# A change to a kernel

A Trainium2 kernel in Tile for eight cores. Each change is traced through the code before it is run; then its result is given, and at the end why.

## The inputs

From the reference program:

~~~python
kernel_name = 'mk_audio_tower_d1_tok_audfeat1024_r4_acee5c'
~~~

The reference program's inputs, by name, type and shape, before any split over the cores:

~~~text
x: bfloat16 [128, 125, 256]
L0_tok_Wv: bfloat16 [256, 256]
L0_tok_bv: bfloat16 [256]
L0_tok_Wo: bfloat16 [256, 256]
L0_tok_bo: bfloat16 [256]
L0_tok_decay_w: bfloat16 [32]
L0_attn_log_dt: bfloat16 [256]
L0_attn_log_A_real: bfloat16 [256, 32]
L0_attn_A_imag: bfloat16 [256, 32]
L0_attn_C: bfloat16 [256, 32, 2]
L0_attn_D: bfloat16 [256]
L0_ffn_rW1: bfloat16 [256, 1024]
L0_ffn_rb1: bfloat16 [1024]
L0_ffn_rW2: bfloat16 [1024, 1024]
L0_ffn_rb2: bfloat16 [1024]
L0_ffn_rW3: bfloat16 [1024, 8]
L0_ffn_rb3: bfloat16 [8]
L0_ffn_eW1: bfloat16 [8, 256, 1024]
L0_ffn_eb1: bfloat16 [8, 1024]
L0_ffn_eW2: bfloat16 [8, 1024, 256]
L0_ffn_eb2: bfloat16 [8, 256]
~~~

## The kernel

This version passes the check below.

~~~python
import math
from contextlib import ExitStack
import numpy as np
import concourse.bass as bass
from concourse import mybir
from concourse.libnrt import PhysicalAddress, get_dma_mask_from_physical, logical_to_physical_core_id
F32 = mybir.dt.float32
F16 = mybir.dt.float16
BF16 = mybir.dt.bfloat16
ALU = mybir.AluOpType
ACT = mybir.ActivationFunctionType
AX = mybir.AxisListType
T_IN = 125
T = 126
D = 256
NB = 16
E = 8
CAP = 19
H = 1024
GB = 4
NG = NB // GB
GT = GB * T
SL = E * CAP
MAGIC = 12582912.0
TWO_PI = 6.2831850
KSC = 512.0
def input_shard_spec():
    ax = ("core_a", "core_b", "hbm")
    return {
        "x": (ax, None, None),
        "L0_attn_log_dt": (ax,),
        "L0_attn_log_A_real": (ax, None),
        "L0_attn_A_imag": (ax, None),
        "L0_attn_C": (ax, None, None),
        "L0_attn_D": (ax,),
    }
ENG = 8
def _route(arm):
    rank = arm.logical % 8
    first = arm.logical - rank
    phys = [logical_to_physical_core_id(first + r, arm.node_id_4, trn_type="TRN2") for r in (rank, 0)]
    free = get_dma_mask_from_physical(phys[0], phys[1])
    mine = [e for e in range(16) if free >> e & 1][:ENG]
    assert len(mine) == ENG
    pa = PhysicalAddress.from_phys(phys[1])
    return rank, pa, sum(1 << e for e in mine)
def _consts():
    f = np.arange(T) + 0.5
    ang = 2 * np.pi * np.outer(np.arange(T), f) / (2 * T)
    fc, fs = np.cos(ang), -np.sin(ang)
    c16 = np.zeros((128, 2 * 128 + 5 * T), np.float16)
    c16[:, 0:128] = np.eye(128)
    c16[:T, 128:128 + T] = np.triu(np.ones((T, T)), 1)
    c16[:T, 256:] = np.concatenate([fc, fs, fc.T, fs.T, -fc.T], axis=1)
    cf = np.zeros((128, 32 + 128), np.float32)
    cf[:, 0:19] = np.arange(CAP) - 1000.0
    cf[:, 19] = -0.5
    cf[:, 20] = math.pi / 2
    for q in range(4):
        cf[32 * q:32 * q + 32, 24 + q] = 1.0
    cf[:, 32:] = np.arange(128)
    return c16, cf
def kernel(tc, ins, outs):
    nc = tc.nc
    out = outs[0]
    import ml_dtypes
    bf = ml_dtypes.bfloat16
    c16_np, cf_np = _consts()
    c_f16 = nc.inline_tensor(c16_np, name="c_f16")
    c_bf = nc.inline_tensor(np.eye(128).astype(bf), name="c_bf")
    c_f = nc.inline_tensor(cf_np, name="c_f")
    c_z = nc.inline_tensor(np.zeros((256,), bf), name="c_z")
    x = ins["x"]
    g_ = lambda k: ins["L0_" + k]
    V = nc.vector
    mult, add, sub = ALU.mult, ALU.add, ALU.subtract
    with (
        tc.sbuf_pool(name="cst", bufs=1) as cp,
        tc.sbuf_pool(name="wrk", bufs=2) as wp,
        tc.psum_pool(name="ps", bufs=1) as pp,
        tc.tile_pool(name="dr", bufs=1, space=bass.MemoryType.DRAM) as dp,
        ExitStack() as late_stack,
    ):
        ph_stack = ExitStack()
        ph = ph_stack.enter_context(tc.sbuf_pool(name="ph", bufs=1))
        def se_ps(shape, dt=F32, name="se"):
            return pp.tile(shape, dt, name=name, tag="se", bufs=4)
        def mm_ps(shape, dt=F32, name="mm"):
            return pp.tile(shape, dt, name=name, tag="mm", bufs=3)
        def tp_ps(shape, dt, name="tp"):
            return pp.tile(shape, dt, name=name, tag="tp", bufs=1)
        ld = nc.sync.dma_start
        la = ph.tile([128, 8], BF16, name="la")
        ldt = ph.tile([128, 32], BF16, name="ldt")
        ai = ph.tile([128, 8], BF16, name="ai")
        cc_ = ph.tile([128, 8, 2], BF16, name="cc_")
        cfs = cp.tile([128, 32 + 128], F32, name="cfs")
        wbuf = dp.tile([288], BF16, name="wbuf")
        wb = wbuf[:]
        w_in = g_("tok_decay_w")
        flat = lambda k, off, dims: bass.AP(g_(k), off, dims)
        zs = c_z[0:125]
        wo = ph.tile([128, 2, D], BF16, name="wo")
        wv = ph.tile([128, 2, D], BF16, name="wv")
        idb = cp.tile([128, 128], BF16, name="idb")
        wt = cp.tile([T_IN, T], BF16, name="wt")
        wtr = ph.tile([T_IN, T], BF16, name="wtr")
        x_sb = ph.tile([T_IN, NB, D], BF16, name="x_sb")
        c16 = cp.tile([128, 256 + 5 * T], F16, name="c16")
        idh = c16[:, 0:128]
        ustr = c16[:, 128:256]
        dft = [c16[:T, 256 + i * T:256 + (i + 1) * T] for i in range(5)]
        rows = ph.tile([1, 640], BF16, name="rows")
        bvc = ph.tile([128, 2], BF16, name="bvc")
        brow = ph.tile([96, 128], BF16, name="brow")
        ld(ldt[:], flat("attn_log_dt", 0, [[0, 128], [1, 32]]))
        nc.scalar.dma_start(la[:], flat("attn_log_A_real", 0, [[1, 128], [128, 8]]))
        ld(cfs[:], c_f[:, :])
        nc.scalar.dma_start(ai[:], flat("attn_A_imag", 0, [[1, 128], [128, 8]]))
        ld(bass.AP(wb.tensor, wb.offset, [[157, 2], [1, 125]]), bass.AP(zs.tensor, 0, [[125, 2], [1, 125]]))
        ld(wbuf[125:157], w_in[:])
        ld(idb[:], c_bf[:, :])
        ld(wo[:], g_("tok_Wo")[:, :].rearrange("(a p) k -> p a k", p=128))
        ld(wv[:], g_("tok_Wv")[:, :].rearrange("(a p) d -> p a d", p=128))
        ld(x_sb[:, 0:GB], x[0:GB].rearrange("b t d -> t b d"))
        ld(cc_[:], flat("attn_C", 0, [[2, 128], [256, 8], [1, 2]]))
        ld(wtr[:], bass.AP(wb.tensor, wb.offset + 32, [[1, T_IN], [1, T]]))
        ld(c16[:], c_f16[:, :])
        ld(rows[:, 0:256], g_("tok_bo")[:].unsqueeze(0))
        ld(rows[:, 512:544], w_in[:].unsqueeze(0))
        ld(bvc[:], g_("tok_bv")[:].rearrange("(a p) -> p a", p=128))
        ld(rows[:, 256:288], g_("attn_D")[:].unsqueeze(0))
        for g in range(1, NG):
            ld(x_sb[:, g * GB:(g + 1) * GB], x[g * GB:(g + 1) * GB].rearrange("b t d -> t b d"))
        ld(rows[:, 544:552], g_("ffn_rb3")[:].unsqueeze(0))
        ld(brow[0:8], g_("ffn_rb1")[:].rearrange("(m p) -> m p", p=128))
        ld(brow[8:16], g_("ffn_rb2")[:].rearrange("(m p) -> m p", p=128))
        ld(brow[16:80], g_("ffn_eb1")[:, :].rearrange("e (m p) -> (e m) p", p=128))
        ld(brow[80:96], g_("ffn_eb2")[:, :].rearrange("e (m p) -> (e m) p", p=128))
        rw1 = cp.tile([128, 2, H], BF16, name="rw1")
        ld(rw1[:], g_("ffn_rW1")[:, :].rearrange("(k p) h -> p k h", p=128))
        rw2 = cp.tile([128, 8, H], BF16, name="rw2")
        rw3 = cp.tile([128, 8, E], BF16, name="rw3")
        ew1 = cp.tile([128, E, 2, H], BF16, name="ew1")
        ew2 = cp.tile([128, E, 8, D], BF16, name="ew2")
        def load_big():
            V.tensor_copy(rw2[0:1, 0, 0:1], ksl[0:1, 0:1])
            for k in range(8):
                ld(rw2[:, k], g_("ffn_rW2")[k * 128:(k + 1) * 128, :])
            ld(rw3[:], g_("ffn_rW3")[:, :].rearrange("(k p) e -> p k e", p=128))
            for e in range(E):
                ld(ew1[:, e], g_("ffn_eW1")[e].rearrange("(k p) h -> p k h", p=128))
                ld(ew2[:, e], g_("ffn_eW2")[e].rearrange("(k p) d -> p k d", p=128))
        ones = cp.tile([1, 128], F16, name="ones")
        V.memset(ones[:], 1.0)
        wz = ph.tile([128, 512], F16, name="wz")
        V.memset(wz[:], 0.0)
        wps = se_ps([128, 512], name="wps")
        for _ in range(4):
            nc.tensor.matmul(wps[:], lhsT=wz[:, 0:128], rhs=wz[:], start=True, stop=True)
        G = nc.gpsimd
        for _ in range(10):
            nc.tensor.matmul(wps[:], lhsT=wz[:, 0:128], rhs=wz[:], start=True, stop=True)
        sp = ph.tile([128, 28, 8], F32, name="sp")
        dt4 = ph.tile([128, 8, 4], F32, name="dt4")
        cnt = [0]
        def S():
            cnt[0] += 1
            return sp[:, cnt[0] - 1]
        dt, eA, na, b, th, tau = S(), S(), S(), S(), S(), S()
        with tc.manual_schedule(engines={mybir.EngineType.Activation}):
            nc.scalar.activation(dt4[:].rearrange("p h q -> p (h q)"), ldt[:], ACT.Exp)
            nc.scalar.activation(eA, la[:], ACT.Exp)
            mq = cfs[:, 24:28].unsqueeze(1).to_broadcast([128, 8, 4])
            V.tensor_tensor(dt4[:], dt4[:], mq, mult)
            V.tensor_reduce(dt, dt4[:], AX.X, add)
            V.scalar_tensor_tensor(th, ai[:], 1.0 / (2 * math.pi), dt, mult, mult)
            V.scalar_tensor_tensor(na, eA, -1.0, dt, mult, mult)
            BIG = [128, 8, 128]
            lg_ = cfs[:, 32:160].unsqueeze(1).to_broadcast(BIG)
            bt = lambda nm, d=F32: ph.tile(BIG, d, name=nm)
            th_b, rr = bt("th_b"), bt("rr")
            fr, ab = th_b, rr
            en, cs, sn = bt("en", F16), bt("cs", F16), bt("sn", F16)
            vr, vi = cs, sn
            V.tensor_tensor(th_b[:], th.unsqueeze(2).to_broadcast(BIG), lg_, mult)
            nc.scalar.activation(tau, na, ACT.Tanh, scale=-0.5)
            for hh in range(8):
                nc.scalar.activation(en[:, hh], cfs[:, 32:160], ACT.Exp, scale=na[:, hh:hh + 1])
            fr1, s1, sb_ = S(), S(), S()
            V.tensor_scalar(fr1, th, MAGIC, MAGIC, add, sub)
            V.tensor_scalar(rr[:], th_b[:], MAGIC, MAGIC, add, sub)
            V.tensor_tensor(fr1, th, fr1, sub)
            V.tensor_tensor(fr[:], th_b[:], rr[:], sub)
            woT = ph.tile([128, 2, D], BF16, name="woT")
            wtp = tp_ps([128, 2, D], BF16)
            for a in range(2):
                for k in range(2):
                    nc.tensor.transpose(wtp[:, k, a * 128:(a + 1) * 128], wo[:, a, k * 128:(k + 1) * 128], idb[:])
            nc.scalar.copy(woT[:], wtp[:])
            V.tensor_scalar(ab[:].bitcast(mybir.dt.int32), fr[:].bitcast(mybir.dt.int32), 0x7FFFFFFF, None, ALU.bitwise_and)
            wr0 = wtr[:]
            G.tensor_copy(wt[:], bass.AP(wr0.tensor, wr0.offset + T - 1, [list(wr0.ap[0]), [-1, T]]))
            wcp = mm_ps([128, 2, D], name="wcp")
            for dch in range(2):
                for k in range(2):
                    nc.tensor.matmul(
                        wcp[:, dch], lhsT=wv[:, k, dch * 128:(dch + 1) * 128], rhs=woT[:, k],
                        start=(k == 0), stop=(k == 1),
                    )
            wct = ph.tile([128, 2, D], F16, name="wct")
            bcp = mm_ps([1, D], name="bcp")
            for k in range(2):
                nc.tensor.matmul(bcp[:], lhsT=bvc[:, k:k + 1], rhs=woT[:, k], start=(k == 0), stop=(k == 1))
            nc.scalar.copy(wct[:], wcp[:])
            nc.scalar.activation(s1, fr1, ACT.Sin, scale=TWO_PI / 2)
            nc.scalar.activation(sb_, fr1, ACT.Sin, scale=TWO_PI)
            nc.scalar.activation(sn[:], fr[:], ACT.Sin, scale=TWO_PI)
            nc.scalar.activation(cs[:], ab[:], ACT.Sin, scale=-TWO_PI, bias=cfs[:, 20:21])
        em, ee, zr, zi, t1, t2, t3, t4, den = S(), S(), S(), S(), S(), S(), S(), S(), S()
        cr, ci, wr_, wi_, CR, CI = S(), S(), S(), S(), S(), S()
        V.tensor_scalar(t1, tau, 1.0, None, add)
        V.reciprocal(t1, t1)
        V.scalar_tensor_tensor(em, tau, -2.0, t1, mult, mult)
        V.tensor_scalar(ee, em, 1.0, None, add)
        V.tensor_tensor(den, eA, eA, mult)
        V.tensor_tensor(t3, ai[:], ai[:], mult)
        V.tensor_tensor(den, den, t3, add)
        V.reciprocal(den, den)
        V.tensor_scalar(den, den, 2.0 * KSC, None, mult)
        V.tensor_tensor(cr, cc_[:, :, 0], den, mult)
        V.tensor_tensor(ci, cc_[:, :, 1], den, mult)
        V.tensor_tensor(t2, s1, s1, mult)
        V.tensor_tensor(t2, t2, ee, mult)
        V.scalar_tensor_tensor(zr, t2, -2.0, em, mult, add)
        V.tensor_tensor(zi, ee, sb_, mult)
        V.tensor_tensor(t1, zi, ai[:], mult)
        V.tensor_tensor(t2, zr, eA, mult)
        V.tensor_tensor(wr_, t1, t2, sub)
        V.tensor_tensor(t3, zi, eA, mult)
        V.tensor_tensor(t4, zr, ai[:], mult)
        V.scalar_tensor_tensor(wi_, t3, -1.0, t4, mult, sub)
        V.tensor_tensor(t1, cr, wr_, mult)
        V.tensor_tensor(t2, ci, wi_, mult)
        V.tensor_tensor(CR, t1, t2, sub)
        V.tensor_tensor(t3, cr, wi_, mult)
        V.tensor_tensor(t4, ci, wr_, mult)
        V.scalar_tensor_tensor(CI, t3, -1.0, t4, mult, sub)
        crb = ph.tile([128, 8, 4], F16, name="crb")
        cib = ph.tile([128, 8, 4], F16, name="cib")
        V.tensor_tensor(crb[:], CR.unsqueeze(2).to_broadcast([128, 8, 4]), mq, mult)
        V.tensor_tensor(cib[:], CI.unsqueeze(2).to_broadcast([128, 8, 4]), mq, mult)
        sw = ph.tile([1, 1], F32, name="sw")
        V.tensor_reduce(sw[:], rows[:, 512:544], AX.X, add)
        bc = ph.tile([1, D], F16, name="bc")
        V.scalar_tensor_tensor(bc[:], bcp[:], sw[:], rows[:, 0:256], mult, add)
        for _ in range(8):
            nc.tensor.matmul(wps[:], lhsT=wz[:, 0:128], rhs=wz[:], start=True, stop=True)
        bcbp = mm_ps([T, D], name="bcbp")
        nc.tensor.matmul(bcbp[:], lhsT=ones[:, :T], rhs=bc[:], start=True, stop=True)
        bcb = ph.tile([T, D], F32, name="bcb")
        nc.scalar.copy(bcb[:], bcbp[:])
        V.tensor_tensor(vi[:], en[:], sn[:], mult)
        V.tensor_tensor(vr[:], en[:], cs[:], mult)
        ksl = ph.tile([T, 64], F16, name="ksl")
        ksa = ph.tile([T, 8, 64], F16, name="ksa")
        ks = ph.tile([T, 2, D], F16, name="ks")
        def k_spectrum():
            ktp = mm_ps([128, 32], name="ktp")
            for hh in range(8):
                o = ktp[:, 4 * hh:4 * hh + 4]
                nc.tensor.matmul(o, lhsT=vr[:, hh], rhs=crb[:, hh], start=True, stop=False)
                nc.tensor.matmul(o, lhsT=vi[:, hh], rhs=cib[:, hh], start=False, stop=True)
            kts = ph.tile([T, 32], F16, name="kts")
            V.tensor_scalar(kts[:], ktp[:T], 1.0 / KSC, None, mult)
            V.scalar_tensor_tensor(kts[0:1], ktp[0:1], 1.0 / KSC, rows[:, 256:288], mult, add)
            khp = mm_ps([T, 2, 32], name="khp")
            for c in range(2):
                nc.tensor.matmul(khp[:, c], lhsT=dft[c], rhs=kts[:], start=True, stop=True)
            V.tensor_scalar(ksl[:], khp[:].rearrange("p c h -> p (c h)"), 1.0 / T, None, mult)
            with tc.collective(replica_groups=[list(range(8))], shared_outs=[ksa[:]], sems=1) as cc:
                cc.remote_dma_broadcast_einops(ksa[:], ksl[:], remote_sem=cc.sems[0], repeat="R p f -> S p R f")
                cc.wait_inc(cc.sems[0], 16, acquire=[ksa[:]])
        def ks_merge():
            V.tensor_copy(ks[:].rearrange("p c (r h) -> p c r h", r=8), ksa[:].rearrange("p r (c h) -> p c r h", c=2))
        bia = cp.tile([128, 96], F32, name="bia")
        nb1 = cp.tile([128, E, 8], F32, name="nb1")
        b1h = cp.tile([128, E, 8], F16, name="b1h")
        rb3 = cp.tile([1, GB, E], F16, name="rb3")
        def biases():
            btp = tp_ps([128, 96], BF16)
            nc.tensor.transpose(btp[:], brow[:], idb[:96, :96])
            nc.scalar.copy(bia[:], btp[:])
            G.tensor_scalar(nb1[:].rearrange("p e m -> p (e m)"), bia[:, 16:80], -1.0, None, mult)
            G.tensor_copy(b1h[:].rearrange("p e m -> p (e m)"), bia[:, 16:80])
            G.tensor_copy(rb3[:], rows[:, 544:552].unsqueeze(1).to_broadcast([1, GB, E]))
        h_sb = cp.tile([T, NB, D], F32, name="h_sb")
        usa = ph.tile([T, 8, 2, 2, D], F16, name="usa")
        ev = [0]
        def evac_relu(dst, src, bias):
            ev[0] += 1
            if ev[0] % 2:
                nc.scalar.activation(dst, src, ACT.Relu, bias=bias)
            else:
                nc.vector.tensor_scalar(dst, src, bias, 0.0, ALU.add, ALU.max)
        def evac_copy(dst, src):
            ev[0] += 1
            if ev[0] % 2:
                nc.scalar.copy(dst, src)
            else:
                nc.vector.tensor_copy(dst, src)
        def ln(src, norm_src, dst, nm):
            st = wp.tile([T, 2, 6], F32, name="st" + nm)
            mv = wp.tile([T, 2, 2], F32, name="mv" + nm)
            rs = wp.tile([T, 2], F32, name="rs" + nm)
            for i in range(2):
                V.bn_stats(st[:, i], src[:, i])
                V.bn_aggr(mv[:, i], st[:, i])
            G.tensor_scalar(rs[:], mv[:, :, 1], 1e-5, None, add)
            G.tensor_tensor(rs[:], rs[:], cfs[:T, 19:20].to_broadcast([T, 2]), ALU.pow)
            if nm == "b":
                nr = wp.tile([T, 2], F32, name="nr")
                G.tensor_tensor(nr[:], mv[:, :, 0], rs[:], mult)
                G.tensor_scalar(nr[:], nr[:], -1.0, None, mult)
                for i in range(2):
                    nc.scalar.activation(dst[:, i], norm_src[:, i], ACT.Identity, bias=nr[:, i:i + 1], scale=rs[:, i:i + 1])
            else:
                for i in range(2):
                    V.tensor_scalar(dst[:, i], norm_src[:, i], mv[:, i, 0:1], rs[:, i:i + 1], sub, mult)
        ztok = {}
        zTs = {}
        lt = None
        everys, ccs, cstack = [], [None], [None]
        def a1(c):
            sT = wp.tile([128, 2, 2, T], F16, name="sT")
            sps = se_ps([128, 2, 2, T], name="sps")
            for k in range(2):
                for i in range(2):
                    nc.tensor.matmul(sps[:, k, i], lhsT=x_sb[:, 2 * c + i, k * 128:(k + 1) * 128], rhs=wt[:], start=True, stop=True)
            nc.scalar.copy(sT[:], sps[:])
            return sT
        def a2(c, sT):
            hp = se_ps([T, 2, D], name="hp")
            for i in range(2):
                for k in range(2):
                    nc.tensor.matmul(hp[:, i], lhsT=sT[:, k, i], rhs=wct[:, k], start=(k == 0), stop=(k == 1))
            hs = h_sb[:, 2 * c:2 * c + 2]
            V.tensor_tensor(hs, hp[:], bcb[:].unsqueeze(1).to_broadcast([T, 2, D]), add)
            u = wp.tile([T, 2, D], F16, name="u")
            ln(hs, hs, u, "a")
            return u
        def a3(c, u):
            for q in range(2):
                up = se_ps([T, 2, D], name="up")
                nc.tensor.matmul(up[:], lhsT=dft[q], rhs=u[:], start=True, stop=True)
                nc.scalar.copy(usa[:, c, q], up[:])
        def b1(c):
            us_ = usa[:, c].rearrange("p a b d -> p (a b) d")
            pa = ph.tile([T, 2, 2, D], F16, name="pa", bufs=2)
            pb = ph.tile([T, 2, 2, D], F16, name="pb", bufs=2)
            V.tensor_tensor(pa[:].rearrange("p a b d -> p (a b) d"), us_, ks[:, 0].unsqueeze(1).to_broadcast([T, 4, D]), mult)
            V.tensor_tensor(pb[:].rearrange("p a b d -> p (a b) d"), us_, ks[:, 1].unsqueeze(1).to_broadcast([T, 4, D]), mult)
            if c < 2:
                return ((dft[2], pa[:, 0]), (dft[3], pa[:, 1]), (dft[3], pb[:, 0]), (dft[4], pb[:, 1]))
            V.tensor_tensor(pa[:, 0], pa[:, 0], pb[:, 1], sub)
            G.tensor_tensor(pa[:, 1], pa[:, 1], pb[:, 0], add)
            return ((dft[2], pa[:, 0]), (dft[3], pa[:, 1]))
        def b2(c, y):
            g = c // 2
            if c % 2 == 0:
                ztok[g] = wp.tile([T, GB, D], F16, name="zt", bufs=4)
                zTs[g] = wp.tile([128, 2, GT], F16, name="zT", bufs=3)
            yp = se_ps([T, 2, D], name="yp")
            for n, (lw, rv) in enumerate(y):
                nc.tensor.matmul(yp[:], lhsT=lw, rhs=rv, start=(n == 0), stop=(n == len(y) - 1))
            hs = h_sb[:, 2 * c:2 * c + 2]
            V.tensor_tensor(hs, yp[:], hs, add)
            o = 2 * (c % 2)
            ln(hs, hs, ztok[g][:, o:o + 2], "b")
        def b3(c):
            g = c // 2
            zt, zT = ztok[g], zTs[g]
            o = 2 * (c % 2)
            tp = tp_ps([128, 2, 2, T], F16)
            for k in range(2):
                for i in range(2):
                    nc.tensor.transpose(tp[:, k, i], zt[:, o + i, k * 128:(k + 1) * 128], idh[:T, :T])
            nc.scalar.copy(zT[:, :, o * T:(o + 2) * T], tp[:].rearrange("p k b t -> p k (b t)"))
        def gen_b(cs_):
            ys = {}
            n = len(cs_)
            for j in range(n + 2):
                if 0 <= j - 2 < n:
                    b3(cs_[j - 2])
                    yield
                if j < n:
                    ys[j] = b1(cs_[j])
                    yield
                if 0 <= j - 1 < n:
                    b2(cs_[j - 1], ys[j - 1])
                    yield
        h2s = {}
        h2buf = cp.tile([128, 8, GT + 2], F16, name="h2buf")
        V.memset(h2buf[:, :, GT:], 0.0)
        def gen_r(g):
            zT = zTs[g]
            h1 = wp.tile([128, 8, GT], F16, name="h1", bufs=1)
            for m in range(8):
                ps = mm_ps([128, GT], name="l1")
                for k in range(2):
                    nc.tensor.matmul(ps[:], lhsT=rw1[:, k, m * 128:(m + 1) * 128], rhs=zT[:, k], start=(k == 0), stop=(k == 1))
                evac_relu(h1[:, m], ps[:], bia[:, m:m + 1])
                yield
            h2 = h2s[g] = h2buf[:, :, 0:GT]
            for m in range(8):
                ps = mm_ps([128, GT], name="l2")
                for k in range(8):
                    nc.tensor.matmul(ps[:], lhsT=rw2[:, k, m * 128:(m + 1) * 128], rhs=h1[:, k], start=(k == 0), stop=(k == 7))
                    if k in (1, 3, 5):
                        yield
                if g < 2:
                    nc.scalar.activation(h2[:, m], ps[:], ACT.Relu, bias=bia[:, 8 + m:9 + m])
                else:
                    evac_relu(h2[:, m], ps[:], bia[:, 8 + m:9 + m])
                yield
        rt = {}
        def gen_post(g):
            lp = tp_ps([128, GB, E], F32, name="lp")
            nc.tensor.matmul(lp[:], lhsT=ones[:], rhs=rb3[:], start=True, stop=False, skip_group_check=True)
            for i in range(GB):
                for k in range(8):
                    nc.tensor.matmul(lp[:, i], lhsT=h2buf[:, k, i * T:i * T + 128], rhs=rw3[:, k], start=False, stop=(k == 7), skip_group_check=True)
            lg = wp.tile([T, GB, E], F32, name="lg")
            V.tensor_copy(lg[:], lp[:T])
            m8 = wp.tile([T, GB, 8], F32, name="m8")
            for i in range(GB):
                V.max(m8[:, i], lg[:, i])
            mask = wp.tile([T, GB, E], F16, name="mask")
            V.tensor_tensor(mask[:], lg[:], m8[:, :, 1:2].to_broadcast([T, GB, E]), ALU.is_ge)
            V.tensor_tensor(lg[:], lg[:], m8[:, :, 0:1].to_broadcast([T, GB, E]), ALU.subtract)
            ex = wp.tile([T, GB, E], F32, name="ex")
            nc.scalar.activation(ex[:], lg[:], ACT.Exp)
            yield
            pp_ = tp_ps([T, GB, E], F32, name="pos")
            nc.tensor.matmul(pp_[:], lhsT=ustr[:T, :T], rhs=mask[:], start=True, stop=True)
            sm = wp.tile([T, GB], F32, name="smx")
            V.tensor_reduce(sm[:], ex[:], AX.X, ALU.add)
            V.reciprocal(sm[:], sm[:])
            gate = wp.tile([T, GB, E], F16, name="gate")
            V.tensor_tensor(gate[:], ex[:], sm[:].unsqueeze(2).to_broadcast([T, GB, E]), ALU.mult)
            pm = wp.tile([T, GB, E], F32, name="pm")
            V.scalar_tensor_tensor(pm[:], mask[:], -1000.0, pp_[:], ALU.mult, ALU.add)
            P = wp.tile([T, GB, E, CAP], F16, name="P")
            Gt = wp.tile([T, GB, E, CAP], F16, name="G")
            pmb = pm[:].rearrange("p b e -> p (b e)").unsqueeze(2).to_broadcast([T, GB * E, CAP])
            gtb = gate[:].rearrange("p b e -> p (b e)").unsqueeze(2).to_broadcast([T, GB * E, CAP])
            V.tensor_tensor(P[:].rearrange("p b e s -> p (b e) s"), pmb, cfs[:T, 0:19].unsqueeze(1).to_broadcast([T, GB * E, CAP]), ALU.is_equal)
            G.tensor_tensor(Gt[:].rearrange("p b e s -> p (b e) s"), P[:].rearrange("p b e s -> p (b e) s"), gtb, ALU.mult)
            rt[g] = (P, Gt)
            yield
        xds, gts, eos = {}, {}, {}
        def gen_head(g):
            P, Gt = rt[g]
            xd = xds[g] = lt.tile([128, 2, E, GB, CAP], F16, name="xd")
            zt = ztok[g]
            for c in range(2):
                for k in range(2):
                    dpp = se_ps([128, 2, E, CAP], name="dpp")
                    for i in range(2):
                        b = 2 * c + i
                        nc.tensor.matmul(dpp[:, i], lhsT=zt[:, b, k * 128:(k + 1) * 128], rhs=P[:, b].rearrange("p e s -> p (e s)"), start=True, stop=True)
                    evac_copy(xd[:, k, :, 2 * c:2 * c + 2, :], dpp[:].rearrange("p b e s -> p e b s"))
                    yield
            GTt = gts[g] = lt.tile([76, GB, 2, T], F16, name="GT")
            gp = tp_ps([76, GB, 2, T], F16)
            for i in range(GB):
                for hf in range(2):
                    nc.tensor.transpose(gp[:, i, hf], Gt[:, i, 4 * hf:4 * hf + 4].rearrange("p e s -> p (e s)"), idh[:T, :T])
            evac_copy(GTt[:], gp[:])
            yield
        NSL = GB * CAP
        def gen_e(g):
            xd = xds[g]
            eo = eos[g] = lt.tile([128, 2, GB, E, CAP], F16, name="eo")
            hids = {}
            def l1(e, mh):
                if mh == 0:
                    hids[e] = lt.tile([128, 8, NSL], F16, name="hid", bufs=3)
                hid = hids[e]
                hps = mm_ps([128, 4, NSL], name="hps")
                for m4 in range(4):
                    m = mh * 4 + m4
                    for k in range(2):
                        nc.tensor.matmul(hps[:, m4], lhsT=ew1[:, e, k, m * 128:(m + 1) * 128], rhs=xd[:, k, e].rearrange("p b s -> p (b s)"), start=(k == 0), stop=(k == 1))
                if mh == 0:
                    V.tensor_tensor(hid[:, 0:4], hps[:], nb1[:, e, 0:4].unsqueeze(2).to_broadcast([128, 4, NSL]), ALU.max)
                else:
                    for m4 in range(4):
                        m = 4 + m4
                        nc.scalar.activation(hid[:, m], hps[:, m4], ACT.Relu, bias=bia[:, 16 + e * 8 + m:17 + e * 8 + m])
            def l2(e, dch):
                hid = hids[e]
                eps_ = se_ps([128, GB, CAP], name="eps")
                for k in range(8):
                    nc.tensor.matmul(eps_[:].rearrange("p b s -> p (b s)"), lhsT=ew2[:, e, k, dch * 128:(dch + 1) * 128], rhs=hid[:, k], start=(k == 0), stop=(k == 7))
                V.tensor_scalar(eo[:, dch, :, e], eps_[:], ec[:, e, dch:dch + 1], None, ALU.add)
            l1(0, 0)
            yield
            l1(0, 1)
            yield
            for e in range(E):
                for q in range(2):
                    if e + 1 < E:
                        l1(e + 1, q)
                        yield
                for q in range(2):
                    l2(e, q)
                    yield
        def gen_tail(g):
            eo, GTt = eos[g], gts[g]
            for c in range(2):
                et = tp_ps([76, 2, 2, 2, 128], F16)
                es = lt.tile([76, 2, 2, 2, 128], F16, name="es")
                for i in range(2):
                    for hf in range(2):
                        for dch in range(2):
                            nc.tensor.transpose(et[:, i, hf, dch], eo[:, dch, 2 * c + i, 4 * hf:4 * hf + 4].rearrange("p e s -> p (e s)"), idh[:])
                nc.scalar.copy(es[:, 0], et[:, 0])
                V.tensor_copy(es[:, 1], et[:, 1])
                yield
                op = se_ps([T, 2, D], name="op")
                for i in range(2):
                    for hf in range(2):
                        nc.tensor.matmul(op[:, i], lhsT=GTt[:, 2 * c + i, hf], rhs=es[:, i, hf].rearrange("p a d -> p (a d)"), start=(hf == 0), stop=(hf == 1))
                b0 = g * GB + 2 * c
                og = lt.tile([T, 2, D], BF16, name="og")
                V.tensor_tensor(og[:], op[:], h_sb[:, b0:b0 + 2], add)
                if g % 2 == 0 and c == 0:
                    cstack[0] = ExitStack()
                    ccs[0] = cstack[0].enter_context(
                        tc.collective(
                            replica_groups=[list(range(8))], shared_outs=[t[:] for t in everys], sems=4, stream=f"out{g // 2}"
                        )
                    )
                cc = ccs[0]
                n = 2 * (g % 2) + c
                every = everys[n]
                for arm in tc.SwitchCoreId([mybir.EngineType.Pool], n=512):
                    rank, pa, mask = _route(arm)
                    cc.remote_dma(
                        every[:, rank], og[:].rearrange("p b d -> p (b d)"), remote_sem=cc.sems[n],
                        pid=pa.pnc, routing_id=pa.rid, dma_engine_mask=mask,
                    )
                    if rank == 0:
                        cc.wait_inc(cc.sems[n], 8 * ENG, acquire=[every[:]])
                if n == 3:
                    cstack[0].close()
                for r in range(8):
                    nc.sync.dma_start(
                        out[r * NB + b0:r * NB + b0 + 2].rearrange("b t d -> t b d"),
                        every[:, r].rearrange("p (b d) -> p b d", b=2),
                    )
                yield
        ec = cp.tile([128, E, 2], F32, name="ec")
        def gen_init_e():
            ecp = se_ps([128, E, 2], name="ecp")
            for e in range(E):
                for dch in range(2):
                    for k in range(4):
                        nc.tensor.matmul(ecp[:, e, dch:dch + 1], lhsT=ew2[:, e, k, dch * 128:(dch + 1) * 128], rhs=b1h[:, e, k:k + 1], start=(k == 0), stop=(k == 3))
            V.tensor_tensor(ec[:].rearrange("p e d -> p (e d)"), ecp[:].rearrange("p e d -> p (e d)"), bia[:, 80:96], add)
            yield
        def gen_swap():
            nonlocal lt
            ph_stack.close()
            lt = late_stack.enter_context(tc.sbuf_pool(name="late", bufs=2, reuse_waits="tile"))
            for c in range(4):
                everys.append(lt.tile([T, 8, 2 * D], BF16, name=f"every{c}", bufs=1))
                V.memset(everys[c][:], 0.0)
            yield
        def seq(*fs):
            for f in fs:
                yield from f()
        def weave(main, bg, every, first=0):
            for n, _ in enumerate(main):
                if bg is not None and n >= first and (n - first) % every == 0:
                    next(bg, None)
        def drain(bg):
            for _ in bg:
                pass
        sT_, u_, y_ = {}, {}, {}
        def stage(c, s):
            if s == 0:
                sT_[c] = a1(c)
            elif s == 1:
                u_[c] = a2(c, sT_.pop(c))
            elif s == 2:
                a3(c, u_.pop(c))
            elif s == 3:
                y_[c] = b1(c)
            elif s == 4:
                b2(c, y_.pop(c))
            else:
                b3(c)
        stage(0, 0)
        stage(1, 0)
        k_spectrum()
        load_big()
        for c, s in ((0, 1), (1, 1), (0, 2), (1, 2)):
            stage(c, s)
        ks_merge()
        for c, s in ((0, 3), (1, 3), (0, 4), (1, 4), (0, 5), (1, 5)):
            stage(c, s)
        biases()
        todo = [(2 * i + s, -s, c) for i, c in enumerate(range(2, 8)) for s in range(6)]
        def gen_rest():
            for _, s, c in sorted(todo):
                stage(c, -s)
                yield
        bb = gen_rest()
        for _ in range(6):
            next(bb)
        weave(gen_r(0), bb, 2)
        b_rest = bb
        bb = seq(lambda: gen_post(0), lambda: b_rest, gen_init_e, gen_swap, lambda: gen_head(0))
        weave(gen_r(1), bb, 2)
        drain(bb)
        bb = gen_post(1)
        weave(gen_e(0), bb, 8, 2)
        drain(bb)
        bb = seq(lambda: gen_tail(0), lambda: gen_head(1))
        weave(gen_r(2), bb, 4, 2)
        drain(bb)
        bb = gen_post(2)
        weave(gen_e(1), bb, 8, 2)
        drain(bb)
        bb = seq(lambda: gen_tail(1), lambda: gen_head(2))
        weave(gen_r(3), bb, 4, 2)
        drain(bb)
        bb = seq(lambda: gen_post(3), lambda: gen_head(3))
        weave(gen_e(2), bb, 4, 2)
        drain(bb)
        bb = gen_tail(2)
        weave(gen_e(3), bb, 4, 2)
        drain(bb)
        drain(gen_tail(3))
~~~

## The check

Each version is built for the chip and then run in the instruction-level simulator with its race detector on. The run must end, and the outputs must be finite and agree with the reference within bounds. A version can fail by a data race, a semaphore race, a deadlock, NaN or inf, wrong values, a read of memory that it has not written, or a refusal by the build. The simulator fills memory that was never written with NaN and refuses most reads of bytes that still belong to an earlier tile. Tile gives a tile its slot at its first write; tiles of one tag take their slots in the order in which the code first writes them, while other ready work may be reordered; a deadlock over slots is found when the kernel is built. The race detector takes semaphore waits and drains, with what follows from them, as order. Queue order serves between TensorE's matmuls and transposes, except in the row-tile case below; on another engine it does not order a compute instruction's write after an earlier compute instruction's read, whatever the distance. It also counts as data races, when nothing orders them, two engines on one PSUM bank and 32-partition quadrant, reads included; two matmuls from different row tiles of one tiling mode into one bank and quadrant; and two Pool instructions in which different Q7 cores both read or both write the same 16 partitions, the cores being counted from each operand's start partition. A wait on an engine's compute instruction covers its earlier compute instructions. Most reads of SBUF or PSUM bytes last written under another tensor's name are refused, padding included.

## Change 1, to the kernel above

~~~diff
--- before.py
+++ after.py
@@ -316,12 +316,10 @@
             for i in range(2):
                 V.bn_stats(st[:, i], src[:, i])
                 V.bn_aggr(mv[:, i], st[:, i])
-            G.tensor_scalar(rs[:], mv[:, :, 1], 1e-5, None, add)
-            G.tensor_tensor(rs[:], rs[:], cfs[:T, 19:20].to_broadcast([T, 2]), ALU.pow)
+            G.scalar_tensor_tensor(rs[:], mv[:, :, 1], 1e-5, cfs[:T, 19:20].to_broadcast([T, 2]), add, ALU.pow)
             if nm == "b":
                 nr = wp.tile([T, 2], F32, name="nr")
-                G.tensor_tensor(nr[:], mv[:, :, 0], rs[:], mult)
-                G.tensor_scalar(nr[:], nr[:], -1.0, None, mult)
+                G.scalar_tensor_tensor(nr[:], mv[:, :, 0], -1.0, rs[:], mult, mult)
                 for i in range(2):
                     nc.scalar.activation(dst[:, i], norm_src[:, i], ACT.Identity, bias=nr[:, i:i + 1], scale=rs[:, i:i + 1])
             else:
@@ -376,7 +374,7 @@
             hs = h_sb[:, 2 * c:2 * c + 2]
             V.tensor_tensor(hs, yp[:], hs, add)
             o = 2 * (c % 2)
-            ln(hs, hs, ztok[g][:, o:o + 2], "b")
+            ln(hs, hs, ztok[g][:, o:o + 2], "b" if c > 1 else "c")
         def b3(c):
             g = c // 2
             zt, zT = ztok[g], zTs[g]
~~~

### Trace

1. Hunks in order.
 - Hunk 1a: two Pool instructions that made `rs` become one `G.scalar_tensor_tensor(rs[:], mv[:, :, 1], 1e-5, cfs[:T, 19:20].to_broadcast([T, 2]), add, ALU.pow)`. It touches tags `rsa`/`rsb`, `mv`, and `cfs` column 19.
 - Hunk 1b: two Pool instructions that made `nr` become one `G.scalar_tensor_tensor(nr[:], mv[:, :, 0], -1.0, rs[:], mult, mult)`.
 - Hunk 2: `b2` passes `"b" if c > 1 else "c"`. This brings new tags `stc`, `mvc`, `rsc` in `wp`; `nr` is no longer made for c = 0 and 1.

2. Is the arithmetic of 1a unchanged? The argument order in passing code is (out, in0, scalar, in1, op0, op1), as in `V.scalar_tensor_tensor(zr, t2, -2.0, em, mult, add)`, which means t2·(−2)+em. The new line is therefore (var + 1e-5) pow cfs[19]. `cf[:, 19] = -0.5` supplies the exponent, so the result is (var+eps)^−0.5. The old pair had the same base and exponent order. The values agree.

3. Is the arithmetic of 1b unchanged? The new form is (mean · −1) · rs; the old was (mean · rs) · −1. A sign change does not alter rounding, so they are equal. `nr` feeds `bias=nr[:, i:i + 1]` as before.

4. Are the operands legal in shape and place? `mv[:, :, 1]` is [126, 2] with step 2 fp32, `cfs` is step 0 over 2, and `rs` is [126, 2]. All are SBUF fp32 starting at partition 0. No PSUM operand reaches Pool: `src` is `h_sb`, and only `V.bn_stats` reads it. The ban on Pool touching PSUM is not met.

5. Is the instruction itself allowed on Pool? The printed code calls `scalar_tensor_tensor` only on `V`; on `G` it shows `tensor_scalar`, `tensor_tensor` (with `ALU.pow` and `mult`) and `tensor_copy`. Each ALU operation is thus already used on Pool, but the fused opcode is not. The Trainium skill's VectorE page names `scalar_tensor_tensor` in a Vector check and does not say whether Pool has it. This stays an open build risk that no printed line closes.

6. Is Pool ordering sound? The `rs` write is followed by the `nr` read of `rs`, both on partitions 0–125. The Trainium skill's GPSIMD page says that core k serves partitions 16k to 16k+15 of each instruction, so producer and consumer of a partition are the same core. The tile dependency on `rs` also remains for Tile to track. The old in-place write of `rs` disappears, which removes one hazard.

7. Hunk 2, first trips: `stage(0, 4)` calls `b2(0)`, nm = "c". `st`, `mv`, `rs` receive slots at their first writes by `bn_stats`, `bn_aggr` and the Pool line. The condition `nm == "b"` is false, so `V.tensor_scalar(dst[:, i], norm_src[:, i], mv[:, i, 0:1], rs[:, i:i + 1], sub, mult)` runs: (h − mean)·rs. That equals Identity with bias −mean·rs and scale rs, up to rounding. Both pointer scalars are fp32, so the shared-dtype rule holds. `dst` is `ztok[0][:, 0:2]`, fp16, written on both i, so `b3(0)` reads written bytes.

8. c = 1 writes `ztok[0][:, 2:4]` likewise, with the second slot of each "c" tag. The middle trip c = 4 and the last c = 7 use "b": six uses over 2 slots. Could a slot never be released? The readers of `rs`, `nr`, `mv` are all in the same `ln` call; nothing holds a tile over a later call. No slot cycle arises.

9. Space. Per partition, `cp` totals about 114720 bytes and `wp` before the change 33184. New tags add (64+32+32)·2 = 256, giving 33440. `ph` totals about 59168: `usa` 16384, `pa`+`pb` 8192, `th_b`+`rr` 8192, `x_sb` 8192, three F16 BIG tiles 6144, the rest about 12064. The sum is 207328 against about 212,800, leaving about 5,500. `late` at 56320 is smaller than `ph`. It fits.

10. Neighbours on Vector: the four added `V.tensor_scalar` wait for Pool's `rs` through Tile's tracked dependency. Their inputs start at partition 0, so no quadrant mismatch.

11. Weighing. No race, slot or value fault is found. The riskiest new access is `G.scalar_tensor_tensor` reading `mv` and `cfs`; step 2's `cf[:, 19] = -0.5` and step 4's SBUF operands close it as data. The remaining risk is refusal of the fused opcode on Pool. The forecast is a pass, with H as the chief alternative.

Verdict before the run: it passes the check (chance of passing: 52 in 100).

### Result

The version was refused by the build.

~~~text
ValueError: I-371: Engine Pool is invalid for TensorScalarPtr instruction. Must be DVE. A scalar_tensor_tensor runs only on the Vector engine (DVE), and the compiler refuses the program. Use nc.vector.scalar_tensor_tensor
~~~

## Trying a fix

Step 5 names the fault: I-371 refuses `scalar_tensor_tensor` on Pool, TensorScalarPtr being DVE only. Both new `G.scalar_tensor_tensor` lines break this. The `nr` fusion can move to `V`; `rs` needs Pool's `ALU.pow`, printed only as `G.tensor_tensor`, so that pair returns.

~~~diff
--- before.py
+++ after.py
@@ -317,8 +317,9 @@
                 V.bn_stats(st[:, i], src[:, i])
                 V.bn_aggr(mv[:, i], st[:, i])
-            G.scalar_tensor_tensor(rs[:], mv[:, :, 1], 1e-5, cfs[:T, 19:20].to_broadcast([T, 2]), add, ALU.pow)
+            G.tensor_scalar(rs[:], mv[:, :, 1], 1e-5, None, add)
+            G.tensor_tensor(rs[:], rs[:], cfs[:T, 19:20].to_broadcast([T, 2]), ALU.pow)
             if nm == "b":
                 nr = wp.tile([T, 2], F32, name="nr")
-                G.scalar_tensor_tensor(nr[:], mv[:, :, 0], -1.0, rs[:], mult, mult)
+                V.scalar_tensor_tensor(nr[:], mv[:, :, 0], -1.0, rs[:], mult, mult)
                 for i in range(2):
                     nc.scalar.activation(dst[:, i], norm_src[:, i], ACT.Identity, bias=nr[:, i:i + 1], scale=rs[:, i:i + 1])
~~~

No fused opcode is left on Pool, and the `rs` pair has already passed. `nr` stays one instruction, now on Vector, with two SBUF inputs from partition 0 and a wait on Pool's `rs` from Tile. The new c tags add 256 bytes, already counted in step 9, which leaves about 5,500. What remains is a fault of hunk 2 that the refusal hid, such as a small rounding shift tipping a near tie in routing; that is unlikely. Chance of passing: 91 in 100.

The patched version passed the check.

The run confirms that the refusal is gone and the rest passes; nothing was run on a chip. The patch cures the fault and gives up the `rs` fusion. "`rs` needs Pool's `ALU.pow`" is not shown: no run tried the power on Vector. The about 5,500 bytes of step 9 are what is left after the 256 bytes of the new c tags are counted. The `nr` fusion and hunk 2 passed together, so neither is proven alone.

## Why change 1 failed

The rule that decides the case comes from the message: the engine alone is refused, whatever the shapes, dtypes and values. Either Pool line alone breaks it, the `rs` line in every `ln` call and the `nr` line where `nm == "b"`. Before the change the same arithmetic was split into `G.tensor_scalar` and `G.tensor_tensor`, both accepted on Pool, so no fused instruction reached it.

On a chip. The build refuses this version, so no program exists and nothing reaches a chip.

The trace in hindsight. Step 5 reached the right place and left it undecided: "This stays an open build risk that no printed line closes." Step 11 then forecast a pass over that open risk.

The printed code gave a strong hint, though not the rule: every `scalar_tensor_tensor` in the passing kernel is on `V`, while Pool work is written as pairs, such as `G.tensor_tensor(nr[:], mv[:, :, 0], rs[:], mult)` followed by a `G.tensor_scalar` by -1.0. Two separate Pool instructions where one would do suggest that the fused one is unavailable there.

Step 9's space total does not bear on the refusal, and the patched version adds no tile to it. Step 7's "c" branch stands in the patched version, which passed the check.

To carry over. When a change fuses a Pool `tensor_scalar` and `tensor_tensor` into one `scalar_tensor_tensor`, check that the instruction itself exists on that engine, not only its ALU operations: it is accepted on the Vector engine alone.
